# A change to a kernel

A Trainium2 kernel in raw Bass for eight cores. Each change is traced through the code before it is run; then its result is given, and at the end why.

## The inputs

The reference program's inputs, by name, type and shape, before any split over the cores:

~~~text
L0_attn_x: float32 [8, 2048, 2048]
L0_attn_rms_w: float32 [2048]
L0_attn_wq: float32 [2048, 2048]
L0_attn_bq: float32 [2048]
L0_attn_wk: float32 [2048, 2048]
L0_attn_bk: float32 [2048]
L0_attn_wv: float32 [2048, 2048]
L0_attn_bv: float32 [2048]
L0_attn_wo: float32 [2048, 2048]
L0_attn_bo: float32 [2048]
L0_ffn_wq_gate: int32 [5632, 2048]
L0_ffn_s_gate: float32 [5632]
L0_ffn_wq_up: int32 [5632, 2048]
L0_ffn_s_up: float32 [5632]
L0_ffn_wq_down: int32 [2048, 5632]
L0_ffn_s_down: float32 [2048]
~~~

## The kernel

This version passes the check below. Parts that the changes do not touch are left out, as marked.

~~~python
import numpy as np
import ml_dtypes
from contextlib import ExitStack
from types import SimpleNamespace
import concourse.bass as bass
import concourse.mybir as mybir
from concourse.bass_utils import run_bass_kernel_spmd
F32 = mybir.dt.float32
BF16 = mybir.dt.bfloat16
I32 = mybir.dt.int32
AF = mybir.ActivationFunctionType
ALU = mybir.AluOpType
AX = mybir.AxisListType
D, T, HID = 2048, 2048, 5632
NDC, NH, NHC = D // 128, D // 128, HID // 128
TF, QG = 1024, 256
EPS = 1e-5
NEG = -3.0e38
INV_SQRT_HD = 2.0 / np.sqrt(128.0)
UC = 64.0
class CFG:
    def __init__(self):
        self.D, self.T, self.HID = D, T, HID
        self.NDC, self.NH, self.NHC = NDC, NH, NHC
        self.QG = QG
        self.theta = 10000.0
FULL = CFG()
class Tally:
    def __init__(self, nc, es, name, step, book):
        self.sem = es.enter_context(nc.semaphore(name))
        self.step = step
        self.n = 0
        self.known = name in book
        self.when = book.setdefault(name, {})
    def up(self, *keys):
        self.n += self.step
        for k in keys:
            self.when[k] = self.n
        return self.sem, self.step
    def at(self, key):
        return self.sem, self.when[key] if self.known else 1
def build_once(book):
    nc = bass.Bass("TRN2", target_bir_lowering=False)
    c = SimpleNamespace()
    dt = lambda n, s, ty, k="ExternalInput": nc.dram_tensor(n, s, ty, kind=k).ap()
# ... lines 46 to 68 left out
    c.wg_sc = dt("wg_sc", [NHC * 128, NDC * 128], BF16, "Internal")
    c.wu_sc = dt("wu_sc", [NHC * 128, NDC * 128], BF16, "Internal")
    c.wd_sc = dt("wd_sc", [NDC * 128, NHC * 128], BF16, "Internal")
    c.aoD = dt("aoD", [D, T], BF16, "Internal")
    c.out = dt("out", [D, T], F32, "ExternalOutput")
    es = ExitStack()
    with es:
        sb = lambda n, s, ty: es.enter_context(nc.sbuf_tensor(n, s, ty))
        c.ones_bf = sb("ones_bf", [128, 128], BF16)
        c.ones_f = sb("ones_f", [16, 128], F32)
        c.zero_pt = sb("zero_pt", [128, 1], F32)
        c.tri = sb("tri", [128, 2, 128], BF16)
        c.sel = sb("sel", [128, 128], BF16)
        c.id16 = sb("id16", [16, 16], F32)
        c.km = sb("km", [16, 3], F32)
        c.qm = sb("qm", [16, 2], F32)
        c.uu = sb("uu", [16, 2], F32)
        c.dg = sb("dg", [16, 32], F32)
        c.ubs = sb("ubs", [128, 32], F32)
        c.ubp = sb("ubp", [128, 16], F32)
        c.s_bq = sb("s_bq", [128, NH], F32)
        c.s_bk = sb("s_bk", [128, NH], F32)
        c.s_bv = sb("s_bv", [128, NH], F32)
        c.s_bo = sb("s_bo", [128, NDC], F32)
        c.s_gam = sb("s_gam", [128, NDC], F32)
        c.s_sg = sb("s_sg", [128, NHC], F32)
        c.s_su = sb("s_su", [128, NHC], F32)
        c.s_sde = sb("s_sde", [128, NDC], F32)
        tal = lambda n, step=1: Tally(nc, es, n, step, book)
        S = SimpleNamespace()
        S.const_in = tal("const_in", 16)
        S.const_set = tal("const_set")
        S.pe = tal("pe_done")
        S.act = tal("act_done")
        S.dve = tal("dve_done")
        S.xq_in = [tal(f"xq_in{i}", 16) for i in range(NDC)]
        S.xb_in = [tal(f"xb_in{i}", 16) for i in range(2)]
        S.xp_in = [tal(f"xp_in{i}", 16) for i in range(2)]
        S.w_in4 = [[tal(f"w_in4{i}{j}", 16) for j in range(2)] for i in range(4)]
        S.raw_in = [[tal(f"raw_in{i}{j}", 16) for j in range(2)] for i in range(4)]
        S.kept = [[tal(f"kept{i}{j}", 16) for j in range(2)] for i in range(4)]
        S.y_in = [[tal(f"y_in{i}{j}", 16) for j in range(4)] for i in range(2)]
        S.y_out = [[tal(f"y_out{i}{j}", 16) for j in range(4)] for i in range(2)]
        S.pool = tal("pool_done")
        S.X_in = [tal(f"X_in{i}", 16) for i in range(NDC)]
        S.xs_in = [tal(f"xs_in{i}", 16) for i in range(2)]
        S.w_in = [tal(f"w_in{i}", 16) for i in range(4)]
        S.Y_in = [tal(f"Y_in{i}", 16) for i in range(NDC)]
        S.rope_in = [tal(f"rope_in{i}", 16) for i in range(2)]
        S.rq_in = [tal(f"rq_in{i}", 16) for i in range(2)]
        S.ao_out = [tal(f"ao_out{i}", 16) for i in range(2)]
        S.oc_out = [tal(f"oc_out{i}", 16) for i in range(2)]
        for p in range(2):
            with ExitStack() as ph:
                F = alloc_ffn(nc, ph, p)
                block = ph.enter_context(nc.Block())
                src, dst = (c.xT, c.R1) if p == 0 else (c.R2, c.out)
                f = Ffn(c, S, F, p, src, dst)
                block.tensor(f.pe)
                block.scalar(f.act)
                block.vector(f.dve)
                block.gpsimd(f.pool)
                block.sync(f.sp)
            if p == 0:
                with ExitStack() as ph:
                    A = alloc_attn(nc, ph)
                    block = ph.enter_context(nc.Block())
                    a = Attn(c, S, A)
                    block.tensor(a.pe)
                    block.scalar(a.act)
                    block.vector(a.dve)
                    block.gpsimd(a.pool)
                    block.sync(a.sp)
    return nc
def build_nc():
    book = {}
    build_once(book)
    return build_once(book)
NHP = NHC // 2
SLICE = NHP // 2
GW = SLICE * 128
B12, B21, B11, B22 = 0, 1, 2, 3
BANK = (B12, B21, B12, B11, B21, B11, B22)
BLOCKS = ("22", "11", "12", "21")
SUMS = {0: ("11", "12", 1), 3: ("11", "22", 1), 4: ("21", "22", 1), 5: ("12", "22", -1), 6: ("21", "11", -1)}
LAST_SUM = {"22": 5, "11": 6, "12": 5, "21": 6}
class Set:
    def __init__(self, n, ti, kind, sl, i):
        self.n, self.ti, self.kind, self.sl, self.i = n, ti, kind, sl, i
        self.nj = SLICE if kind == "d" else NDC // 2
        self.base = 4 if kind == "u" else 0
def all_sets():
    out = []
    for ti in range(T // TF):
        for sl in range(2):
            for hp in range(sl * SLICE, (sl + 1) * SLICE):
                out.append(Set(len(out), ti, "g", sl, hp))
                out.append(Set(len(out), ti, "u", sl, hp))
            for m in range(NDC // 2):
                out.append(Set(len(out), ti, "d", sl, m))
    return out
SETS = all_sets()
STORE = lambda s: s.i % 2 == 1
PER_TILE = len(SETS) // 2
DOWN = {(s.ti, s.sl, s.i): s.n for s in SETS if s.kind == "d"}
def before_in_bank(s):
    for q in reversed(SETS[:s.n]):
        if q.base == s.base:
            return q
    return None
BEFORE = [before_in_bank(s) for s in SETS]
def alloc_ffn(nc, ph, u):
    F = SimpleNamespace()
    base = nc.sbuf_base
    F.arena = ph.enter_context(nc.sbuf_tensor(f"f{u}_arena", [128, 209664 // 4], F32))
    at = lambda n, s, ty, off: nc.alloc_sbuf_tensor_at(f"f{u}_{n}", s, ty, offset=base + off)
    oX, oG = 0, 57344
    oW = oG + 78848
    oGT = oW + 13 * 2816
    oS = oGT + 16384
    oP = oS + 12288
    F.xf = [at(f"xf{k}", [128, NDC // 2, 512], BF16, oX + k * 8192) for k in range(7)]
    F.gf = [at(f"gf{k}", [128, SLICE, 512], BF16, oG + k * SLICE * 1024) for k in range(7)]
    F.wb = [[at(f"wb{b}{i}", [128, GW], BF16, oW + (j * 2 + i) * 2816) for i in range(2)]
            for j, b in enumerate(BLOCKS)]
    F.ws = {k: at(f"ws{k}", [128, GW], BF16, oW + (8 + j) * 2816) for j, k in enumerate(SUMS)}
    F.gt = [[at(f"gt{i}{b}", [128, 512], F32, oGT + (i * 4 + b) * 2048) for b in range(4)] for i in range(2)]
    F.s5 = at("s5", [128, 512], F32, oS)
    F.v = at("v", [128, 512], F32, oS + 2048)
    F.M = at("M", [128, TF], F32, oS + 4096)
    F.R = at("R", [128, TF], F32, oS + 8192)
    F.xp = [at(f"xp{i}", [128, TF], F32, oP + i * 4096) for i in range(2)]
    F.xb = [at(f"xb{i}", [128, TF], BF16, oP + i * 2048) for i in range(2)]
    F.sq = [at(f"sq{i}", [128, TF], BF16, oP + 4096 + i * 2048) for i in range(2)]
    F.tmp = F.xp[0]
    F.xq = [at(f"xq{i}", [128, TF], F32, oG + i * 4096) for i in range(NDC)]
    F.ps = ph.enter_context(nc.psum_tensor(f"f{u}_ps", [128, 8, 512], F32))
    return F
class Ffn:
    def __init__(self, c, S, F, p, src, dst):
        self.c, self.S, self.F, self.p, self.src, self.dst = c, S, F, p, src, dst
    def raw(self, s):
        return self.p == 0 and (s.ti == 0 or STORE(s))
    def keeps(self, s):
        return self.p == 0 and (s.ti == 1) == STORE(s)
    def granule(self, n, k):
        if k in SUMS:
            return self.F.ws[k][:, 0:SETS[n].nj * 128]
        return self.block(n, ("22", "11")[k - 1])
    def block(self, n, b):
        return self.F.wb[BLOCKS.index(b)][n % 2][:, 0:SETS[n].nj * 128]
    def block_hbm(self, n, b, kept):
        c, s = self.c, SETS[n]
        r, h = 2 * s.i + int(b[0]) - 1, int(b[1]) - 1
        if s.kind == "d":
            t = c.wd_sc if kept else c.wd_t
            o = (s.sl * 2 + h) * GW
        else:
            t = (c.wg_sc if kept else c.wg_t) if s.kind == "g" else (c.wu_sc if kept else c.wu_t)
            o = h * s.nj * 128
        return t[r * 128:(r + 1) * 128, o:o + s.nj * 128]
    def wait_block(self, e, n, b):
        S, p = self.S, self.p
        if n < 2:
            return
        i = BLOCKS.index(b)
        if i < 2:
            e.wait_ge(*S.pe.at(("m", p, n - 2, i + 1)))
        e.wait_ge(*S.dve.at(("sum", p, n - 2, LAST_SUM[b])))
        if self.keeps(SETS[n - 2]):
            e.wait_ge(*S.kept[i][n % 2].at(n - 2))
    def pe(self, e):
        c, S, F, p = self.c, self.S, self.F, self.p
        if p == 0:
            e.wait_ge(*S.const_set.at("ones"))
        for b in (B11, B22):
            for o in range(4):
                e.matmul(F.ps[:, b, o * 128:(o + 1) * 128], c.ones_bf[:], c.ones_bf[:], start=(o == 0), stop=(o == 3))
        for dc in range(NDC):
            self.pe_stats(e, 0, dc)
        for s in SETS:
            self.pe_set(e, s)
    def pe_stats(self, e, ti, dc):
        c, S, F, p = self.c, self.S, self.F, self.p
        if ti and dc == 0:
            u = SETS[DOWN[(0, 0, 0)] - 1].n
            for b in (B12, B21, B11, B22):
                e.wait_ge(*S.dve.at(("y", p, u, b)))
        if ti:
# ... lines 258 to 268 left out
    def pe_set(self, e, s):
        c, S, F, p = self.c, self.S, self.F, self.p
        n, q = s.n, BEFORE[s.n]
        first = s.i == s.sl * SLICE and s.kind != "d"
        for k in range(7):
# ... lines 274 to 284 left out
            if k == 5:
                e.wait_ge(*S.act.at(("v", p, n)))
            if k == 6:
                e.wait_ge(*S.dve.at(("x", p, n)))
            if k in SUMS:
                e.wait_ge(*S.dve.at(("sum", p, n, k)))
            elif self.raw(s):
                e.wait_ge(*S.act.at(("cv", n, BLOCKS[k - 1])))
            else:
                e.wait_ge(*S.w_in4[k - 1][n % 2].at((p, n)))
            w = self.granule(n, k)
            for j in range(s.nj):
                if s.kind == "g" and first and s.sl == 0 and k < 2:
                    e.wait_ge(*(S.dve if k else S.act).at(("xf", p, s.ti, j)))
                if s.kind == "d" and s.i == 0 and k == 0 and j == SLICE - 1:
                    e.wait_ge(*S.act.at(("hf", p, n - 1, 1)))
                if s.kind == "d" and s.i == 0 and k == 1 and j == SLICE - 1:
                    e.wait_ge(*S.dve.at(("hf", p, n - 1)))
                rhs = F.gf[k][:, j, :] if s.kind == "d" else F.xf[k][:, j, :]
                m = e.matmul(F.ps[:, bank, :], w[:, j * 128:(j + 1) * 128], rhs,
                             start=(j == 0 and k < 2), stop=(j == s.nj - 1), skip_group_check=(k > 1))
            m.then_inc(*S.pe.up(("m", p, n, k)))
            if k == 5 and s.kind == "d" and s.sl == 0 and s.ti == 0:
                for dc in (2 * s.i, 2 * s.i + 1):
                    self.pe_stats(e, 1, dc)
    def act(self, e):
        c, S, F, p = self.c, self.S, self.F, self.p
        for dc in range(NDC):
            e.wait_ge(*S.xq_in[dc].at(p))
            if dc >= 2:
                e.wait_ge(*S.pe.at(("st", p, 0, dc - 2)))
            e.activation(F.xb[dc % 2][:], F.xq[dc][:], AF.Copy).then_inc(*S.act.up(("xb", p, dc)))
        self.act_mean(e, 0)
        self.act_rstd(e, 0)
        if p == 0:
            for b in ("11", "12", "22", "21"):
                self.act_convert(e, 0, b)
        for j in range(NDC // 2):
            self.act_cast(e, 0, j, F.xq[j], F.xq[j + 8])
        for s in SETS:
            self.act_set(e, s)
        for h in range(4):
            e.wait_ge(*S.y_out[1][h].at((p, SETS[-1].n)))
            e.wait_ge(*S.y_out[0][h].at((p, SETS[-1].n - 1)))
    def act_mean(self, e, ti):
        c, S, F, p = self.c, self.S, self.F, self.p
        e.wait_ge(*S.pe.at(("st", p, ti, NDC - 1)))
        if ti:
            e.wait_ge(*S.dve.at(("xn", p, 0, NDC // 2 - 1)))
        e.activation(F.M[:], F.ps[:, 4:6, :].rearrange("p a b -> p (a b)"), AF.Copy, scale=1.0 / D).then_inc(
            *S.act.up(("mean", p, ti)))
    def act_rstd(self, e, ti):
        S, F, p = self.S, self.F, self.p
        e.wait_ge(*S.dve.at(("ve", p, ti)))
        e.activation(F.tmp[:], F.tmp[:], AF.Ln).then_inc(*S.act.up(("ln", p, ti)))
        e.wait_ge(*S.act.at(("ln", p, ti)))
        e.activation(F.R[:], F.tmp[:], AF.Exp, scale=-0.5).then_inc(*S.act.up(("rstd", p, ti)))
    def act_cast(self, e, ti, j, lo, hi):
        S, F, p = self.S, self.F, self.p
        e.wait_ge(*S.dve.at(("xn", p, ti, j)))
        e.activation(F.xf[4][:, j, :], lo[:, 0:512], AF.Copy)
        e.activation(F.xf[0][:, j, :], hi[:, 512:1024], AF.Copy).then_inc(*S.act.up(("xf", p, ti, j)))
    def act_convert(self, e, n, b):
        c, S, F, p = self.c, self.S, self.F, self.p
        w = self.block(n, b)
        i = BLOCKS.index(b)
        e.wait_ge(*S.raw_in[i][n % 2].at(n))
        e.activation(w, w, AF.Identity, bias=c.zero_pt[:]).then_inc(*S.act.up(("cv", n, b)))
        if self.keeps(SETS[n]):
            e.wait_ge(*S.act.at(("cv", n, b)))
            e.dma_start(self.block_hbm(n, b, True), w).then_inc(*S.kept[i][n % 2].up(n % PER_TILE, n))
    def act_set(self, e, s):
        c, S, F, p = self.c, self.S, self.F, self.p
        n = s.n
        ps = lambda b: F.ps[:, s.base + b, :]
        ahead = n + 1 if n + 1 < len(SETS) and self.raw(SETS[n + 1]) else None
        gt = F.gt[s.i % 2]
        prev = SETS[n - 1] if n else None
        if prev is not None and prev.kind == "u" and s.kind == "d":
            self.act_hidden(e, prev, 1)
        if n == PER_TILE:
            self.act_cast(e, 1, NDC // 2 - 1, F.xp[0], F.xp[1])
        e.wait_ge(*S.pe.at(("m", p, n, 0)))
        if n:
            e.wait_ge(*S.dve.at(("t", p, n - 1)))
        e.activation(F.s5[:], ps(B12), AF.Copy).then_inc(*S.act.up(("s5", p, n)))
        if prev is not None and prev.kind == "u" and s.kind != "d":
            self.act_hidden(e, prev, 1)
        if s.kind == "d" and s.ti == 0 and s.sl == 1 and s.i:
            self.act_cast(e, 1, s.i - 1, F.xp[0], F.xp[1])
        if prev is not None and prev.kind == "d":
            self.act_out(e, prev, (B11, B22))
        if s.kind == "g":
            self.act_silu(e, s, B12, 2)
        e.wait_ge(*S.pe.at(("m", p, n, 3)))
        if n:
            e.wait_ge(*S.dve.at(("x", p, n - 1)))
        e.activation(F.v[:], ps(B11), AF.Copy).then_inc(*S.act.up(("v", p, n)))
        if s.kind == "d" and s.ti == 0 and s.sl == 0:
            self.act_square(e, 2 * s.i)
            self.act_square(e, 2 * s.i + 1)
        if s.kind == "g" and s.ti == 0 and s.sl == 1 and s.i == SLICE:
            self.act_mean(e, 1)
        if ahead is not None:
            self.act_convert(e, ahead, "11")
        if s.kind == "g":
            self.act_silu(e, s, B21, 4)
        if ahead is not None:
            self.act_convert(e, ahead, "12")
        if s.kind == "g":
            self.act_silu(e, s, B11, 5)
        if ahead is not None:
            self.act_convert(e, ahead, "22")
        if s.kind == "d":
            self.act_out(e, s, (B12, B21))
        if s.kind == "u":
            self.act_hidden(e, s, 0)
        if s.kind == "g":
            self.act_silu(e, s, B22, 6)
        if ahead is not None:
            self.act_convert(e, ahead, "21")
        if s.kind == "u" and s.ti == 0 and s.sl == 1 and s.i == SLICE:
            self.act_rstd(e, 1)
        if n == len(SETS) - 1:
            self.act_out(e, s, (B11, B22))
    def act_square(self, e, dc):
        S, F, p = self.S, self.F, self.p
        e.wait_ge(*S.xb_in[dc % 2].at((p, dc)))
        if dc >= 2:
            e.wait_ge(*S.pe.at(("st", p, 1, dc - 2)))
        e.activation(F.sq[dc % 2][:], F.xb[dc % 2][:], AF.Square).then_inc(*S.act.up(("sq", p, 1, dc)))
    def act_silu(self, e, s, b, k):
        c, S, F, p = self.c, self.S, self.F, self.p
        r = 2 * s.i + (b == B21 or b == B22)
        e.wait_ge(*S.pe.at(("m", p, s.n, k)))
        if b == B21:
            e.wait_ge(*S.dve.at(("x", p, s.n)))
        if b == B12:
            if s.i >= s.sl * SLICE + 2:
                e.wait_ge(*S.dve.at(("hf", p, s.n - 3)))
            elif s.sl or s.ti:
                for h in range(4):
                    e.wait_ge(*S.y_out[0][h].at((p, self.last_down(s, 0))))
                    e.wait_ge(*S.y_out[1][h].at((p, self.last_down(s, 1))))
        e.activation(F.gt[s.i % 2][b][:], F.ps[:, s.base + b, :], AF.Silu, scale=c.s_sg[:, r:r + 1]).then_inc(
            *S.act.up(("y", p, s.n, b)))
    def last_down(self, s, par):
        n = DOWN[(s.ti, 0, 0)] if s.sl else DOWN[(s.ti - 1, 1, 0)]
        return n + 6 + par
    def act_hidden(self, e, s, h):
        S, F, p = self.S, self.F, self.p
        j = s.i % SLICE
        gt = F.gt[s.i % 2]
        e.wait_ge(*S.dve.at(("y", p, s.n, B22 if h else B11)))
        if s.i == s.sl * SLICE and (s.sl or s.ti) and h == 0:
            e.wait_ge(*S.pe.at(("m", p, self.last_down(s, 1), 4)))
        if h:
            e.activation(F.gf[0][:, j, :], gt[B22][:], AF.Copy).then_inc(*S.act.up(("hf", p, s.n, 1)))
        else:
            e.activation(F.gf[4][:, j, :], gt[B11][:], AF.Copy).then_inc(*S.act.up(("hf", p, s.n, 0)))
    def act_out(self, e, s, blocks):
        S, F, p = self.S, self.F, self.p
        for b in blocks:
            r, o = 2 * s.i + (b == B21 or b == B22), s.ti * TF + 512 * (b == B12 or b == B22)
            e.wait_ge(*S.dve.at(("y", p, s.n, b)))
            e.dma_start(self.dst[r * 128:(r + 1) * 128, o:o + 512], F.gt[s.i % 2][b][:]).then_inc(
                *S.y_out[s.i % 2][b].up((p, s.n)))
    def dve(self, e):
        c, S, F, p = self.c, self.S, self.F, self.p
        if p == 0:
            e.wait_ge(*S.const_in.at("last"))
            e.tensor_scalar(c.s_sde[:], c.s_sde[:], 0.5, None, ALU.mult).then_inc(*S.dve.up("sde"))
            e.wait_ge(*S.dve.at("sde"))
        for dc in range(NDC):
            e.wait_ge(*S.xq_in[dc].at(p))
            if dc >= 2:
                e.wait_ge(*S.pe.at(("st", p, 0, dc - 2)))
            e.tensor_mul(F.sq[dc % 2][:], F.xq[dc][:], F.xq[dc][:]).then_inc(*S.dve.up(("sq", p, 0, dc)))
        self.dve_var(e, 0)
        for k in (0, 3, 4, 5, 6):
            self.dve_sum(e, 0, k)
        for j in range(NDC // 2):
            self.dve_normal(e, 0, j, F.xq[j], F.xq[j + 8])
        for s in SETS:
            self.dve_set(e, s)
        self.dve_y(e, SETS[-1], B22, 6)
    def dve_var(self, e, ti):
        c, S, F, p = self.c, self.S, self.F, self.p
        e.wait_ge(*S.act.at(("mean", p, ti)))
        e.tensor_mul(F.tmp[:], F.M[:], F.M[:]).then_inc(*S.dve.up(("mm", p, ti)))
        e.wait_ge(*S.dve.at(("mm", p, ti)))
        e.scalar_tensor_tensor(F.tmp[:], F.ps[:, 6:8, :].rearrange("p a b -> p (a b)"), 1.0 / D, F.tmp[:],
                               ALU.mult, ALU.subtract).then_inc(*S.dve.up(("var", p, ti)))
        e.wait_ge(*S.dve.at(("var", p, ti)))
        e.tensor_scalar(F.tmp[:], F.tmp[:], EPS, None, ALU.add).then_inc(*S.dve.up(("ve", p, ti)))
    def dve_normal(self, e, ti, j, lo, hi):
        S, F, p = self.S, self.F, self.p
        if j == 0:
            e.wait_ge(*S.act.at(("rstd", p, ti)))
        for h, x in enumerate((lo, hi)):
            if ti:
                e.wait_ge(*S.xp_in[h].at((p, j)))
            e.tensor_sub(x[:], x[:], F.M[:]).then_inc(*S.dve.up(("xc%d" % h, p, ti, j)))
        for h, x in enumerate((lo, hi)):
            e.wait_ge(*S.dve.at(("xc%d" % h, p, ti, j)))
            e.tensor_mul(x[:], x[:], F.R[:]).then_inc(*S.dve.up(("xm%d" % h, p, ti, j), ("xn", p, ti, j)))
        e.wait_ge(*S.dve.at(("xn", p, ti, j)))
        r11, r12, r21, r22 = lo[:, 0:512], lo[:, 512:1024], hi[:, 0:512], hi[:, 512:1024]
        self.five_forms(e, F.xf, j, r11, r12, r21, r22).then_inc(*S.dve.up(("xf", p, ti, j)))
    def five_forms(self, e, f, j, r11, r12, r21, r22):
        e.tensor_sub(f[1][:, j, :], r21, r11)
        e.tensor_sub(f[2][:, j, :], r12, r22)
        e.tensor_add(f[3][:, j, :], r11, r22)
        e.tensor_add(f[5][:, j, :], r21, r22)
        return e.tensor_add(f[6][:, j, :], r11, r12)
    def dve_sum(self, e, n, k):
        c, S, F, p = self.c, self.S, self.F, self.p
        x, y, sign = SUMS[k]
        for b in (x, y):
            if self.raw(SETS[n]):
                e.wait_ge(*S.act.at(("cv", n, b)))
            else:
                e.wait_ge(*S.w_in4[BLOCKS.index(b)][n % 2].at((p, n)))
        if n:
            e.wait_ge(*S.pe.at(("m", p, n - 1, k)))
        e.tensor_tensor(self.granule(n, k), self.block(n, x), self.block(n, y),
                        ALU.add if sign > 0 else ALU.subtract).then_inc(*S.dve.up(("sum", p, n, k)))
    def dve_set(self, e, s):
        c, S, F, p = self.c, self.S, self.F, self.p
        n, q = s.n, BEFORE[s.n]
        ps = lambda b: F.ps[:, s.base + b, :]
        prev = SETS[n - 1] if n else None
        nxt = n + 1 if n + 1 < len(SETS) else None
        if prev is not None and prev.kind != "g":
            self.dve_y(e, prev, B22, 6)
        if prev is not None and prev.kind == "u" and s.kind == "d":
            self.dve_hidden(e, prev, 1)
        if n:
            for k in (4, 5, 6):
# ... lines 524 to 526 left out
        if q is not None:
            e.wait_ge(*(S.act if q.kind == "g" else S.dve).at(("y", p, q.n, B11)))
        elif s.kind == "u":
            e.wait_ge(*S.dve.at(("var", p, 0)))
        e.tensor_sub(ps(B11), ps(B21), F.s5[:]).then_inc(*S.dve.up(("t", p, n)))
        if prev is not None and prev.kind == "u" and s.kind != "d":
            self.dve_hidden(e, prev, 1)
        if s.kind != "g":
            self.dve_y(e, s, B12, 2)
        e.wait_ge(*S.act.at(("v", p, n)))
        if s.kind == "g":
            e.wait_ge(*S.act.at(("y", p, n, B12)))
        e.tensor_add(F.v[:], F.v[:], ps(B12)).then_inc(*S.dve.up(("w", p, n)))
        e.wait_ge(*S.dve.at(("w", p, n)))
        e.wait_ge(*S.pe.at(("m", p, n, 4)))
        if q is not None:
            e.wait_ge(*(S.act if q.kind == "g" else S.dve).at(("y", p, q.n, B22)))
        e.tensor_sub(ps(B22), F.v[:], ps(B21)).then_inc(*S.dve.up(("x", p, n)))
        if s.kind != "g":
            self.dve_y(e, s, B21, 4)
            if nxt is not None:
                self.dve_sum(e, nxt, 0)
            self.dve_y(e, s, B11, 5)
            if nxt is not None:
                self.dve_sum(e, nxt, 3)
        elif nxt is not None:
            self.dve_sum(e, nxt, 0)
            self.dve_sum(e, nxt, 3)
        if s.kind == "u":
            self.dve_hidden(e, s, 0)
        if s.kind == "g" and s.ti == 0 and s.sl == 1 and s.i == SLICE:
            self.dve_var(e, 1)
        if s.kind == "d" and s.ti == 0 and s.sl == 1:
            self.dve_normal(e, 1, s.i, F.xp[0], F.xp[1])
    def dve_y(self, e, s, b, k):
        c, S, F, p = self.c, self.S, self.F, self.p
        r = 2 * s.i + (b == B21 or b == B22)
        g = F.gt[s.i % 2][b]
        e.wait_ge(*S.pe.at(("m", p, s.n, k)))
        if s.kind == "u":
            e.wait_ge(*S.act.at(("y", p, s.n - 1, b)))
            e.scalar_tensor_tensor(g[:], F.ps[:, s.base + b, :], c.s_su[:, r:r + 1], g[:],
                                   ALU.mult, ALU.mult).then_inc(*S.dve.up(("y", p, s.n, b)))
        else:
            e.wait_ge(*S.y_in[s.i % 2][b].at((p, s.n)))
            e.scalar_tensor_tensor(g[:], F.ps[:, s.base + b, :], c.s_sde[:, r:r + 1], g[:],
                                   ALU.mult, ALU.add).then_inc(*S.dve.up(("y", p, s.n, b)))
    def dve_hidden(self, e, s, h):
        S, F, p = self.S, self.F, self.p
        j = s.i % SLICE
        gt = F.gt[s.i % 2]
        if h == 0:
            e.wait_ge(*S.dve.at(("y", p, s.n, B11)))
            if s.i == s.sl * SLICE and (s.sl or s.ti):
                e.wait_ge(*S.pe.at(("m", p, self.last_down(s, 1), 6)))
            e.tensor_sub(F.gf[1][:, j, :], gt[B21][:], gt[B11][:])
            e.tensor_add(F.gf[6][:, j, :], gt[B11][:], gt[B12][:]).then_inc(*S.dve.up(("hg", p, s.n)))
        else:
            e.wait_ge(*S.dve.at(("y", p, s.n, B22)))
            e.tensor_sub(F.gf[2][:, j, :], gt[B12][:], gt[B22][:])
            e.tensor_add(F.gf[3][:, j, :], gt[B11][:], gt[B22][:])
            e.tensor_add(F.gf[5][:, j, :], gt[B21][:], gt[B22][:]).then_inc(*S.dve.up(("hf", p, s.n)))
    def pool(self, e):
        c, S, F, p = self.c, self.S, self.F, self.p
        if p == 0:
            e.memset(c.ones_f[:], 1.0)
            e.memset(c.zero_pt[:], -128.0)
            e.memset(c.ones_bf[:], 1.0).then_inc(*S.const_set.up("ones"))
            self.pool_raw(e, 0)
            self.pool_raw(e, 1)
        for s in SETS:
            if s.n + 2 < len(SETS) and self.raw(SETS[s.n + 2]):
                self.pool_raw(e, s.n + 2)
            if s.ti == 0 and s.sl == 0 and s.n >= 2 * SLICE - 1 and s.n < 2 * SLICE + NDC // 2 - 1:
                self.pool_rows(e, s.n - 2 * SLICE + 1)
    def pool_rows(self, e, i):
        S, F, p = self.S, self.F, self.p
        for dc in (2 * i, 2 * i + 1):
            if dc >= 2:
                e.wait_ge(*S.pe.at(("st", p, 1, dc - 2)))
                e.wait_ge(*S.act.at(("sq", p, 1, dc - 2)))
            else:
                e.wait_ge(*S.act.at(("rstd", p, 0)))
                e.wait_ge(*S.dve.at(("xn", p, 0, NDC // 2 - 1)))
            e.dma_start(F.xb[dc % 2][:], self.src[dc * 128:(dc + 1) * 128, TF:2 * TF]).then_inc(
                *S.xb_in[dc % 2].up((p, dc)))
    def pool_raw(self, e, n):
        S, F, p = self.S, self.F, self.p
        for i, b in enumerate(BLOCKS):
            self.wait_block(e, n, b)
            e.dma_start(self.block(n, b), self.block_hbm(n, b, False)).then_inc(*S.raw_in[i][n % 2].up(n))
    def sp(self, e):
        c, S, F, p = self.c, self.S, self.F, self.p
        if p == 0:
            for d, s in ((c.s_bq, c.bq_col), (c.s_bk, c.bk_col), (c.s_bv, c.bv_col), (c.s_bo, c.bo_col),
                         (c.s_gam, c.gam_col), (c.s_sg, c.sg_col), (c.s_su, c.su_col),
                         (c.sel, c.sel_in), (c.id16, c.id_in)):
                e.dma_start(d[:], s).then_inc(*S.const_in.up(d.name))
            e.dma_start(c.tri[:], c.tri_in.rearrange("p (a b) -> p a b", a=2)).then_inc(*S.const_in.up("tri"))
            e.dma_start(c.s_sde[:], c.sd_col).then_inc(*S.const_in.up("last"))
        for dc in range(NDC):
            e.dma_start(F.xq[dc][:], self.src[dc * 128:(dc + 1) * 128, 0:TF]).then_inc(*S.xq_in[dc].up(p))
        for n in range(2):
            if not self.raw(SETS[n]):
                self.sp_weights(e, n)
        for s in SETS:
            if s.kind == "d":
                self.sp_blocks(e, s)
            if s.n + 2 < len(SETS) and not self.raw(SETS[s.n + 2]):
                self.sp_weights(e, s.n + 2)
    def sp_weights(self, e, n):
        S, F, p = self.S, self.F, self.p
        for i, b in enumerate(BLOCKS):
            self.wait_block(e, n, b)
            if n >= PER_TILE or p:
                e.wait_ge(*S.kept[i][n % 2].at(n % PER_TILE))
            e.dma_start(self.block(n, b), self.block_hbm(n, b, True)).then_inc(*S.w_in4[i][n % 2].up((p, n)))
    def sp_blocks(self, e, s):
        S, F, p = self.S, self.F, self.p
        src = self.dst if s.sl else self.src
        for b in (B12, B21, B11, B22):
            r, o = 2 * s.i + (b == B21 or b == B22), s.ti * TF + 512 * (b == B12 or b == B22)
            if s.i >= 2:
                e.wait_ge(*S.y_out[s.i % 2][b].at((p, s.n - 2)))
            elif b == B12:
                e.wait_ge(*S.dve.at(("hf", p, DOWN[(s.ti, s.sl, 0)] - 1)))
                e.wait_ge(*S.act.at(("hf", p, DOWN[(s.ti, s.sl, 0)] - 1, 1)))
            if s.sl:
                e.wait_ge(*S.y_out[s.i % 2][b].at((p, DOWN[(s.ti, 0, s.i)])))
            e.dma_start(F.gt[s.i % 2][b][:], src[r * 128:(r + 1) * 128, o:o + 512]).then_inc(
                *S.y_in[s.i % 2][b].up((p, s.n)))
        if s.ti == 0 and s.sl == 1:
            for h in range(2):
                if s.i:
                    e.wait_ge(*S.dve.at(("xf", p, 1, s.i - 1)))
                    e.wait_ge(*S.act.at(("xf", p, 1, s.i - 1)))
                else:
                    e.wait_ge(*S.act.at(("rstd", p, 1)))
                dc = s.i + 8 * h
                e.dma_start(F.xp[h][:], self.src[dc * 128:(dc + 1) * 128, TF:2 * TF]).then_inc(
                    *S.xp_in[h].up((p, s.i)))
NT = T // TF
NP = NH // 2
NPIECE = 48
LAG = 2
def alloc_attn(nc, ph):
    A = SimpleNamespace()
    base = nc.sbuf_base
    A.arena = ph.enter_context(nc.sbuf_tensor("a_arena", [128, ARENA // 4], F32))
    at = lambda n, s, ty, off: nc.alloc_sbuf_tensor_at("a_" + n, s, ty, offset=base + off)
    oK, oV = 0, 32768
    oQ = oV + 65536
    oX = oQ + 16384
    oW = oX + 32768
    oR = oW + 16384
    oST = oR + 4096
    oS = oST + 18432
    A.K = [at(f"K{i}", [128, T], BF16, oK + i * 4096) for i in range(NP)]
    A.V = [at(f"V{i}", [128, D], BF16, oV + i * 4096) for i in range(NDC)]
    A.Q = [at(f"Q{i}", [128, TF], BF16, oQ + i * 2048) for i in range(NP)]
    A.X = [at(f"X{i}", [128, TF], BF16, oX + i * 2048) for i in range(NDC)]
    A.W = [at(f"W{i}", [128, D], BF16, oW + i * 4096) for i in range(4)]
    A.ce = at("ce", [128, TF], BF16, oR)
    A.se = at("se", [128, TF], BF16, oR + 2048)
    A.xs_tmp = [at(f"xt{i}", [128, TF], BF16, oR + i * 2048) for i in range(2)]
    A.M = [at(f"M{i}", [128, TF], F32, oST + i * 4096) for i in range(NT)]
    A.R1 = [at(f"R{i}", [128, TF], F32, oST + 8192 + i * 4096) for i in range(NT)]
    A.RS = at("RS", [128, TF], BF16, oST + 16384)
    A.kf = [at(f"kf{i}", [128, TF], BF16, oS + i * 2048) for i in range(4)]
    A.rt = [at(f"rt{i}", [128, TF], BF16, oS + 8192 + i * 2048) for i in range(2)]
    A.xs = [at(f"xs{i}", [128, TF], BF16, oS + 12288 + i * 2048) for i in range(2)]
    A.sq = [at(f"sq{i}", [128, TF], BF16, oS + 16384 + i * 2048) for i in range(2)]
# ... lines 699 to 707 left out
    A.ps = ph.enter_context(nc.psum_tensor("a_ps", [128, 8, 512], F32))
    return A
ARENA = 32768 + 65536 + 16384 + 32768 + 16384 + 4096 + 18432 + 21504
class Item:
    def __init__(self, tt, i, g, kc, r, first, last):
        self.tt, self.i, self.g, self.kc, self.first, self.last = tt, i, g, kc, first, last
        self.diag = r is not None
        self.w0 = (r or 0) * 128
def items(tt):
    out = []
    for i in range(NP):
        for g in range(2):
            gq = 2 * tt + g
            order = [(4 * gq + r, r) for r in range(4)] + [(kc, None) for kc in range(4 * gq)]
            for n, (kc, r) in enumerate(order):
                out.append(Item(tt, i, g, kc, r, n == 0, n == len(order) - 1))
    return out
ITEMS = [items(tt) for tt in range(NT)]
PAIR_END = [[n for n, it in enumerate(ITEMS[tt]) if it.last] for tt in range(NT)]
class Attn:
    def __init__(self, c, S, A):
        self.c, self.S, self.A = c, S, A
    def pair_at(self, tt, n):
        return PAIR_END[tt].index(n) if n in PAIR_END[tt] else None
    def pe(self, e):
        c, S, A = self.c, self.S, self.A
        self.n_sq = 0
        self.pe_stats(e, 0, A.X, 0, NDC)
        for tt in range(NT):
            self.pe_kq(e, tt, "k")
            self.pe_kq(e, tt, "q")
            self.pe_v(e, tt)
            self.pe_softmax(e, tt)
        for tt in range(NT):
            self.pe_out(e, tt)
    def pe_stats(self, e, tt, src, lo, hi):
        c, S, A = self.c, self.S, self.A
        for dc in range(lo, hi):
            x = src[dc] if tt == 0 else src[dc % 2]
            e.wait_ge(*(S.X_in[dc].at(0) if tt == 0 else S.xs_in[dc % 2].at(dc)))
            for o in range(2):
# ... lines 749 to 756 left out
    def pe_kq(self, e, tt, which):
        c, S, A = self.c, self.S, self.A
        for i in range(NP):
            for ab in range(2):
                n = tt * NPIECE + (16 if which == "q" else 0) + i * 2 + ab
                if i:
                    e.wait_ge(*S.act.at(("f", tt, which, i - 1, ab)))
                elif which == "q":
                    e.wait_ge(*S.act.at(("f", tt, "k", NP - 1, ab)))
                elif tt:
                    e.wait_ge(*S.act.at(("p", tt - 1, len(ITEMS[tt - 1]) - 1)))
                e.wait_ge(*S.w_in[n % 4].at(n))
# ... lines 769 to 784 left out
    def pe_norm(self, e, tt, which, i, bank):
        c, S, A = self.c, self.S, self.A
        if i == 0 and tt == 0:
            e.wait_ge(*S.dve.at(("rs", 1)))
        if i == 0 and tt:
            e.wait_ge(*S.dve.at(("ao", tt - 1, 2 * NP - 1, 1)))
        e.wait_ge(*S.pool.at(("sq", self.n_sq)))
        for o in range(2):
            m = e.matmul(A.ps[0:16, bank + o, :], c.sel[:, i * 16:(i + 1) * 16],
                         A.sq[self.n_sq % 2][:, o * 512:(o + 1) * 512], start=(i == 0), stop=(i == NP - 1))
        m.then_inc(*S.pe.up(("sq", self.n_sq), (which + "n", tt, i)))
        self.n_sq += 1
    def pe_v(self, e, tt):
        c, S, A = self.c, self.S, self.A
        for cg in range(4):
            for pc in range(4):
                n = tt * NPIECE + 32 + cg * 4 + pc
                e.wait_ge(*S.w_in[n % 4].at(n))
                for tc in range(8):
                    if cg == 0 and pc == 0 and tc == 6:
                        self.pe_norm(e, tt, "q", NP - 1, 6)
                    if pc == 0:
                        if cg:
                            e.wait_ge(*(S.dve if tc % 2 else S.act).at(("v", tt, cg - 1, tc)))
                        elif tc < 4:
                            e.wait_ge(*S.act.at(("f", tt, "q", NP - 1, tc // 2)))
                        else:
# ... lines 812 to 825 left out
        c, S, A = self.c, self.S, self.A
# ... lines 827 to 853 left out
    def pe_values(self, e, tt, n):
        c, S, A = self.c, self.S, self.A
        it = ITEMS[tt][n]
        P = A.P[n % 4]
# ... lines 858 to 860 left out
        if n == 0:
            e.wait_ge(*S.act.at(("v", tt, 3, 6)))
            e.wait_ge(*S.dve.at(("v", tt, 3, 5)))
            e.wait_ge(*S.dve.at(("ubs", tt)))
        elif it.first:
            e.wait_ge(*S.dve.at(("pv", tt, self.pair_at(tt, n - 1), 1)))
        for h in range(2):
# ... lines 868 to 873 left out
    def pe_spread(self, e, tt, p, h):
        c, S, A = self.c, self.S, self.A
        e.wait_ge(*S.dve.at(("li", tt, p)))
        if h:
            e.wait_ge(*S.dve.at(("ao", tt, p, 0)))
        elif p:
            e.wait_ge(*S.dve.at(("ao", tt, p - 1, 1)))
        else:
            e.wait_ge(*S.dve.at(("v", tt, 3, 7)))
        e.matmul(A.ps[:, 7, :], c.ones_bf[h * 64:h * 64 + 1, :], A.li[h * 64:h * 64 + 1, :],
                 start=True, stop=True).then_inc(*S.pe.up(("sp", tt, p, h)))
    def pe_out(self, e, tt):
        c, S, A = self.c, self.S, self.A
        for doc in range(NDC):
            n = NT * NPIECE + tt * NDC + doc
            b = (doc % 2) * 2
            if doc >= 2:
                e.wait_ge(*S.dve.at(("oc", tt, doc - 2)))
            elif tt:
                e.wait_ge(*S.dve.at(("oc", tt - 1, NDC - 2 + doc)))
            else:
# ... lines 895 to 906 left out
    def act(self, e):
        for tt in range(NT):
            if tt == 0:
                self.act_stats(e, 0)
            self.act_kq(e, tt, "k")
            if tt == 0:
                self.act_stats(e, 1)
            self.act_kq(e, tt, "q")
            self.act_v(e, tt)
            self.act_softmax(e, tt)
    def act_stats(self, e, tt):
        c, S, A = self.c, self.S, self.A
# ... lines 919 to 930 left out
    def act_kq(self, e, tt, which):
        c, S, A = self.c, self.S, self.A
# ... lines 933 to 935 left out
        for i in range(NP):
            for ab in range(2):
                e.wait_ge(*S.pe.at((which, tt, i, ab)))
                if i >= 2:
                    e.wait_ge(*S.dve.at((which, tt, i - 2)))
                elif which == "q":
                    e.wait_ge(*S.dve.at(("k", tt, NP - 2 + i)))
                e.activation(A.kf[(i % 2) * 2 + ab][:], A.ps[:, 2 * ab:2 * ab + 2, :].rearrange("p a b -> p (a b)"),
                             AF.Identity, bias=bias[:, ab * 8 + i:ab * 8 + i + 1]).then_inc(
                    *S.act.up(("f", tt, which, i, ab)))
    def act_v(self, e, tt):
        c, S, A = self.c, self.S, self.A
        e.wait_ge(*S.dve.at(("u", tt)))
        e.activation(c.uu[:], c.uu[:], AF.Ln).then_inc(*S.act.up(("uln", tt)))
        e.wait_ge(*S.act.at(("uln", tt)))
        e.activation(c.uu[:], c.uu[:], AF.Exp, scale=0.5).then_inc(*S.act.up(("urt", tt)))
        for cg in range(4):
            for tc in range(0, 8, 2):
                e.wait_ge(*S.pe.at(("v", tt, cg, tc)))
                e.activation(A.V[tt * 8 + tc][:, cg * 512:(cg + 1) * 512], A.ps[:, tc, :], AF.Copy).then_inc(
                    *S.act.up(("v", tt, cg, tc)))
    def act_softmax(self, e, tt):
        c, S, A = self.c, self.S, self.A
        e.wait_ge(*S.dve.at(("ubp", tt)))
        e.wait_ge(*S.dve.at(("q", tt, NP - 1)))
        for n, it in enumerate(ITEMS[tt]):
            e.wait_ge(*S.pe.at(("s", tt, n)))
            if n >= 4:
                e.wait_ge(*S.pe.at(("pv", tt, n - 4)))
            sl = n % 2
            k = it.g * 8 + it.i
            e.activation(A.P[n % 4][:, :, it.w0:512], A.ps[:, 2 * sl:2 * sl + 2, it.w0:512], AF.Exp,
                         scale=INV_SQRT_HD, bias=c.ubp[:, k:k + 1]).then_inc(*S.act.up(("p", tt, n)))
    def dve(self, e):
        S = self.S
        for tt in range(NT):
            if tt == 0:
                self.dve_stats(e, 0)
                self.dve_xn(e, 0)
            self.dve_kq(e, tt, "k")
            if tt == 0:
                self.dve_stats(e, 1)
            self.dve_kq(e, tt, "q")
            self.dve_bound(e, tt)
            self.dve_v(e, tt)
            self.dve_softmax(e, tt)
        for tt in range(NT):
            self.dve_out(e, tt)
    def dve_stats(self, e, tt):
        c, S, A = self.c, self.S, self.A
# ... lines 986 to 1005 left out
    def dve_xn(self, e, tt):
        c, S, A = self.c, self.S, self.A
        e.wait_ge(*S.dve.at(("rs", tt)))
        for dc in range(NDC):
            e.wait_ge(*S.pool.at(("xc", tt, dc)))
            e.scalar_tensor_tensor(A.X[dc][:], A.xs_tmp[dc % 2][:], c.s_gam[:, dc:dc + 1], A.RS[:],
                                   ALU.mult, ALU.mult).then_inc(*S.dve.up(("xn", tt, dc)))
    def dve_kq(self, e, tt, which):
        c, S, A = self.c, self.S, self.A
        if which == "k":
            for k in range(2):
                e.wait_ge(*S.rope_in[k].at(tt))
            if tt:
                e.wait_ge(*S.pool.at(("bv", tt - 1, 2 * NP - 1, 1)))
        elif tt == 0:
            e.wait_ge(*S.dve.at(("rs", 1)))
        for i in range(NP):
            e.wait_ge(*S.act.at(("f", tt, which, i, 0)))
            if i or which == "q":
                e.wait_ge(*S.dve.at((which, tt, i - 1) if i else ("k", tt, NP - 1)))
            e.tensor_mul(A.rt[0][:], A.ce[:], A.kf[(i % 2) * 2][:]).then_inc(*S.dve.up((which + "c", tt, i)))
            e.wait_ge(*S.act.at(("f", tt, which, i, 1)))
            e.tensor_mul(A.rt[1][:], A.se[:], A.kf[(i % 2) * 2 + 1][:]).then_inc(*S.dve.up((which + "s", tt, i)))
            e.wait_ge(*S.dve.at((which + "s", tt, i)))
            dst = A.K[i][:, tt * TF:(tt + 1) * TF] if which == "k" else A.Q[i][:]
            e.tensor_add(dst, A.rt[0][:], A.rt[1][:]).then_inc(*S.dve.up((which, tt, i)))
    def dve_bound(self, e, tt):
        c, S, A = self.c, self.S, self.A
# ... lines 1034 to 1060 left out
        c, S, A = self.c, self.S, self.A
# ... lines 1062 to 1074 left out
        c, S, A = self.c, self.S, self.A
# ... lines 1076 to 1106 left out
    def dve_take(self, e, tt, p):
        c, S, A = self.c, self.S, self.A
        e.wait_ge(*S.pe.at(("pv", tt, PAIR_END[tt][p])))
        if p:
            e.wait_ge(*S.dve.at(("li", tt, p - 1)))
        e.tensor_copy(A.ls[:], A.ps[:, 6, :]).then_inc(*S.dve.up(("ls", tt, p)))
        if p >= 2:
            e.wait_ge(*S.pool.at(("bv", tt, p - 2, 1)))
        for h in range(2):
            e.tensor_copy(A.pv[p % 2][h][:], A.ps[:, 4 + h, :]).then_inc(*S.dve.up(("pv", tt, p, h)))
    def dve_out(self, e, tt):
        c, S, A = self.c, self.S, self.A
        for doc in range(NDC):
# ... lines 1120 to 1122 left out
            if doc >= 2:
                e.wait_ge(*S.oc_out[doc % 2].at((tt, doc - 2)))
            elif tt:
                e.wait_ge(*S.oc_out[doc % 2].at((tt - 1, NDC - 2 + doc)))
            e.scalar_tensor_tensor(A.oc[doc % 2][:], A.ps[:, b:b + 2, :].rearrange("p a b -> p (a b)"),
# ... lines 1128 to 1130 left out
        c, S, A = self.c, self.S, self.A
# ... lines 1132 to 1177 left out
    def pool_x(self, e, tt, dcs):
        c, S, A = self.c, self.S, self.A
        if tt:
            e.wait_ge(*S.pe.at(("v", tt - 1, 3, 7)))
        for dc in dcs:
            e.dma_start(A.X[dc][:], c.R1[dc * 128:(dc + 1) * 128, tt * TF:(tt + 1) * TF]).then_inc(
                *S.X_in[dc].up(tt))
    def pool_piece(self, e, n):
        c, S, A = self.c, self.S, self.A
        if n >= 4:
            e.wait_ge(*S.pe.at(("w", n - 4)))
        if n >= NT * NPIECE:
            m = (n - NT * NPIECE) % NDC
            src = c.wo_t
        else:
            k, m = (n % NPIECE) // 16, (n % NPIECE) % 16
            src = (c.wk_t, c.wq_t, c.wv_t)[k]
            if k < 2:
                m = (m % 2) * 8 + m // 2
        e.dma_start(A.W[n % 4][:], src[m * 128:(m + 1) * 128, :]).then_inc(*S.w_in[n % 4].up(n))
    def pool_square(self, e, src):
        S, A = self.S, self.A
        if self.m_sq >= 2:
            e.wait_ge(*S.pe.at(("sq", self.m_sq - 2)))
        e.tensor_mul(A.sq[self.m_sq % 2][:], src, src).then_inc(*S.pool.up(("sq", self.m_sq)))
        self.m_sq += 1
    def pool_centre(self, e, tt, dc):
        S, A = self.S, self.A
        if dc >= 2:
            e.wait_ge(*S.dve.at(("xn", tt, dc - 2)))
        e.tensor_sub(A.xs_tmp[dc % 2][:], A.X[dc][:], A.M[tt][:]).then_inc(*S.pool.up(("xc", tt, dc)))
    def pool_softmax(self, e, tt):
        c, S, A = self.c, self.S, self.A
        for dc in range(2 * NP + 2):
# ... lines 1212 to 1218 left out
            for h in range(2 if p >= 0 else 0):
                k = 2 * p + h
                hd = 2 * (p // 2) + h
                if k >= 2:
                    e.wait_ge(*S.ao_out[h].at((tt, k - 2)))
                elif tt:
                    e.wait_ge(*S.ao_out[h].at((tt - 1, 4 * NP - 2 + k)))
                e.wait_ge(*S.dve.at(("ao", tt, p, h)))
# ... lines 1227 to 1229 left out
        c, S, A = self.c, self.S, self.A
# ... lines 1231 to 1245 left out
    def sp(self, e):
        c, S, A = self.c, self.S, self.A
        for tt in range(NT):
            if tt == 0:
                e.wait_ge(*S.dve.at(("xn", 0, NDC - 1)))
            else:
                e.wait_ge(*S.dve.at(("xn", tt, NDC - 1)))
            for k, (buf, src) in enumerate(((A.ce, c.ce_t), (A.se, c.se_t))):
                e.dma_start(buf[:], src[:, tt * TF:(tt + 1) * TF]).then_inc(*S.rope_in[k].up(tt))
            if tt:
                e.wait_ge(*S.pe.at(("v", tt, 3, 7)))
# ... lines 1257 to 1267 left out
        for tt in range(NT):
            for doc in range(NDC):
                if doc >= 2:
                    e.wait_ge(*S.dve.at(("oc", tt, doc - 2)))
                elif tt:
                    e.wait_ge(*S.dve.at(("oc", tt - 1, NDC - 2 + doc)))
                else:
# ... lines 1275 to 1289 left out
    def sp_keep(self, e, tt, doc):
        c, S, A = self.c, self.S, self.A
        e.wait_ge(*S.dve.at(("oc", tt, doc)))
        e.dma_start(c.R2[doc * 128:(doc + 1) * 128, tt * TF:(tt + 1) * TF], A.oc[doc % 2][:]).then_inc(
            *S.oc_out[doc % 2].up((tt, doc)))
def prep_inputs(cfg, x_core, rms_w, wq, bq, wk, bk, wv, bv, wo, bo,
                wg, sg, wu, su, wd, sd):
    D, T, HID = cfg.D, cfg.T, cfg.HID
    NDC, NH, NHC = cfg.NDC, cfg.NH, cfg.NHC
# ... lines 1299 to 1301 left out
    def tile_in_out(w):
        nin, nout = w.shape[0] // 128, w.shape[1] // 128
        return np.ascontiguousarray(
            w.reshape(nin, 128, nout, 128).transpose(2, 1, 0, 3).reshape(nout * 128, nin * 128))
    def tile_quant(w):
        nout, nin = w.shape[0] // 128, w.shape[1] // 128
        return np.ascontiguousarray(
            w.reshape(nout, 128, nin, 128).transpose(0, 3, 2, 1).reshape(nout * 128, nin * 128))
    def tile_down(w):
        return np.ascontiguousarray(
            w.reshape(16, 128, 2, 11, 2, 128).transpose(0, 5, 2, 4, 3, 1).reshape(16 * 128, HID))
# ... lines 1313 to 1329 left out
    def tile_v(w):
        return np.ascontiguousarray(
            w.reshape(4, 4, 128, 4, 512).transpose(3, 0, 2, 1, 4).reshape(4 * 4 * 128, 4 * 512))
# ... lines 1333 to 1375 left out
~~~

## The check

Each version is built for the chip and then run in the instruction-level simulator with its race detector on. The run must end, and the outputs must be finite and agree with the reference within bounds. A version can fail by a data race, a semaphore race, a deadlock, NaN or inf, wrong values, a read of memory that it has not written, or a refusal by the build. The simulator fills memory that was never written with NaN and refuses most reads of bytes that still belong to an earlier tile.

## Change 1, to the kernel above

~~~diff
--- before.py
+++ after.py
@@ -107,8 +107,8 @@
         S.w_in4 = [[tal(f"w_in4{i}{j}", 16) for j in range(2)] for i in range(4)]
         S.raw_in = [[tal(f"raw_in{i}{j}", 16) for j in range(2)] for i in range(4)]
         S.kept = [[tal(f"kept{i}{j}", 16) for j in range(2)] for i in range(4)]
-        S.y_in = [[tal(f"y_in{i}{j}", 16) for j in range(4)] for i in range(2)]
-        S.y_out = [[tal(f"y_out{i}{j}", 16) for j in range(4)] for i in range(2)]
+        S.y_in = [[tal(f"y_in{i}{j}", 16) for j in range(2)] for i in range(2)]
+        S.y_out = [[tal(f"y_out{i}{j}", 16) for j in range(2)] for i in range(2)]
         S.pool = tal("pool_done")
         S.X_in = [tal(f"X_in{i}", 16) for i in range(NDC)]
         S.xs_in = [tal(f"xs_in{i}", 16) for i in range(2)]
@@ -192,7 +192,9 @@
     F.wb = [[at(f"wb{b}{i}", [128, GW], BF16, oW + (j * 2 + i) * 2816) for i in range(2)]
             for j, b in enumerate(BLOCKS)]
     F.ws = {k: at(f"ws{k}", [128, GW], BF16, oW + (8 + j) * 2816) for j, k in enumerate(SUMS)}
-    F.gt = [[at(f"gt{i}{b}", [128, 512], F32, oGT + (i * 4 + b) * 2048) for b in range(4)] for i in range(2)]
+    F.gt = [[at(f"gt{i}{b}", [128, 512], F32, oGT + (i * 4 + (1, 2, 0, 3)[b]) * 2048) for b in range(4)]
+            for i in range(2)]
+    F.rows = [[at(f"rows{i}{h}", [128, 1024], F32, oGT + (i * 2 + h) * 4096) for h in range(2)] for i in range(2)]
     F.s5 = at("s5", [128, 512], F32, oS)
     F.v = at("v", [128, 512], F32, oS + 2048)
     F.M = at("M", [128, TF], F32, oS + 4096)
@@ -323,7 +325,7 @@
             self.act_cast(e, 0, j, F.xq[j], F.xq[j + 8])
         for s in SETS:
             self.act_set(e, s)
-        for h in range(4):
+        for h in range(2):
             e.wait_ge(*S.y_out[1][h].at((p, SETS[-1].n)))
             e.wait_ge(*S.y_out[0][h].at((p, SETS[-1].n - 1)))
     def act_mean(self, e, ti):
@@ -373,7 +375,7 @@
         if s.kind == "d" and s.ti == 0 and s.sl == 1 and s.i:
             self.act_cast(e, 1, s.i - 1, F.xp[0], F.xp[1])
         if prev is not None and prev.kind == "d":
-            self.act_out(e, prev, (B11, B22))
+            self.act_out(e, prev, 1)
         if s.kind == "g":
             self.act_silu(e, s, B12, 2)
         e.wait_ge(*S.pe.at(("m", p, n, 3)))
@@ -396,7 +398,7 @@
         if ahead is not None:
             self.act_convert(e, ahead, "22")
         if s.kind == "d":
-            self.act_out(e, s, (B12, B21))
+            self.act_out(e, s, 0)
         if s.kind == "u":
             self.act_hidden(e, s, 0)
         if s.kind == "g":
@@ -406,7 +408,7 @@
         if s.kind == "u" and s.ti == 0 and s.sl == 1 and s.i == SLICE:
             self.act_rstd(e, 1)
         if n == len(SETS) - 1:
-            self.act_out(e, s, (B11, B22))
+            self.act_out(e, s, 1)
     def act_square(self, e, dc):
         S, F, p = self.S, self.F, self.p
         e.wait_ge(*S.xb_in[dc % 2].at((p, dc)))
@@ -423,7 +425,7 @@
             if s.i >= s.sl * SLICE + 2:
                 e.wait_ge(*S.dve.at(("hf", p, s.n - 3)))
             elif s.sl or s.ti:
-                for h in range(4):
+                for h in range(2):
                     e.wait_ge(*S.y_out[0][h].at((p, self.last_down(s, 0))))
                     e.wait_ge(*S.y_out[1][h].at((p, self.last_down(s, 1))))
         e.activation(F.gt[s.i % 2][b][:], F.ps[:, s.base + b, :], AF.Silu, scale=c.s_sg[:, r:r + 1]).then_inc(
@@ -442,13 +444,12 @@
             e.activation(F.gf[0][:, j, :], gt[B22][:], AF.Copy).then_inc(*S.act.up(("hf", p, s.n, 1)))
         else:
             e.activation(F.gf[4][:, j, :], gt[B11][:], AF.Copy).then_inc(*S.act.up(("hf", p, s.n, 0)))
-    def act_out(self, e, s, blocks):
+    def act_out(self, e, s, h):
         S, F, p = self.S, self.F, self.p
-        for b in blocks:
-            r, o = 2 * s.i + (b == B21 or b == B22), s.ti * TF + 512 * (b == B12 or b == B22)
-            e.wait_ge(*S.dve.at(("y", p, s.n, b)))
-            e.dma_start(self.dst[r * 128:(r + 1) * 128, o:o + 512], F.gt[s.i % 2][b][:]).then_inc(
-                *S.y_out[s.i % 2][b].up((p, s.n)))
+        r = 2 * s.i + h
+        e.wait_ge(*S.dve.at(("y", p, s.n, B22 if h else B11)))
+        e.dma_start(self.dst[r * 128:(r + 1) * 128, s.ti * TF:(s.ti + 1) * TF], F.rows[s.i % 2][h][:]).then_inc(
+            *S.y_out[s.i % 2][h].up((p, s.n)))
     def dve(self, e):
         c, S, F, p = self.c, self.S, self.F, self.p
         if p == 0:
@@ -568,7 +569,7 @@
             e.scalar_tensor_tensor(g[:], F.ps[:, s.base + b, :], c.s_su[:, r:r + 1], g[:],
                                    ALU.mult, ALU.mult).then_inc(*S.dve.up(("y", p, s.n, b)))
         else:
-            e.wait_ge(*S.y_in[s.i % 2][b].at((p, s.n)))
+            e.wait_ge(*S.y_in[s.i % 2][b == B21 or b == B22].at((p, s.n)))
             e.scalar_tensor_tensor(g[:], F.ps[:, s.base + b, :], c.s_sde[:, r:r + 1], g[:],
                                    ALU.mult, ALU.add).then_inc(*S.dve.up(("y", p, s.n, b)))
     def dve_hidden(self, e, s, h):
@@ -644,17 +645,17 @@
     def sp_blocks(self, e, s):
         S, F, p = self.S, self.F, self.p
         src = self.dst if s.sl else self.src
-        for b in (B12, B21, B11, B22):
-            r, o = 2 * s.i + (b == B21 or b == B22), s.ti * TF + 512 * (b == B12 or b == B22)
+        for h in range(2):
+            r = 2 * s.i + h
             if s.i >= 2:
-                e.wait_ge(*S.y_out[s.i % 2][b].at((p, s.n - 2)))
-            elif b == B12:
+                e.wait_ge(*S.y_out[s.i % 2][h].at((p, s.n - 2)))
+            elif h == 0:
                 e.wait_ge(*S.dve.at(("hf", p, DOWN[(s.ti, s.sl, 0)] - 1)))
                 e.wait_ge(*S.act.at(("hf", p, DOWN[(s.ti, s.sl, 0)] - 1, 1)))
             if s.sl:
-                e.wait_ge(*S.y_out[s.i % 2][b].at((p, DOWN[(s.ti, 0, s.i)])))
-            e.dma_start(F.gt[s.i % 2][b][:], src[r * 128:(r + 1) * 128, o:o + 512]).then_inc(
-                *S.y_in[s.i % 2][b].up((p, s.n)))
+                e.wait_ge(*S.y_out[s.i % 2][h].at((p, DOWN[(s.ti, 0, s.i)])))
+            e.dma_start(F.rows[s.i % 2][h][:], src[r * 128:(r + 1) * 128, s.ti * TF:(s.ti + 1) * TF]).then_inc(
+                *S.y_in[s.i % 2][h].up((p, s.n)))
         if s.ti == 0 and s.sl == 1:
             for h in range(2):
                 if s.i:
~~~

### Trace

**Step 1. The hunks.**
- `build_once`: `y_in` and `y_out` shrink from 2×4 to 2×2 semaphores.
- `alloc_ffn`: `gt` blocks are permuted inside their 16 KiB; `rows[i][h]`, [128, 1024] fp32, is laid over them.
- `act`: the closing waits run over h in 0..1.
- `act_set`: three `act_out` calls take a half, 1, 0, 1.
- `act_silu`: its `y_out` waits run over two halves.
- `act_out`: one DMA of a 128×1024 row replaces two of 128×512.
- `dve_y`: the `y_in` index becomes `b == B21 or b == B22`.
- `sp_blocks`: two row loads replace four block loads, with their waits.

**Step 2. Byte layout.** With `B12, B21, B11, B22 = 0, 1, 2, 3`, the tuple `(1, 2, 0, 3)[b]` puts B11 at 0, B12 at 2048, B21 at 4096 and B22 at 6144, plus 8192·i. `rows[i][h]` starts at `(i * 2 + h) * 4096`: for i=0 at 0 and 4096, for i=1 at 8192 and 12288. So row 0 is B11 then B12, and row 1 is B21 then B22. The old DRAM offset was 512 for B12 or B22 and 0 otherwise, and the row was `2 * s.i + (b == B21 or b == B22)`. The new transfer writes columns `ti*1024..` of row 2i+h, so B11 lands at 0 and B12 at 512. Each block meets its old address. The end is 16384 bytes after `oGT`, exactly `oS`; there is no growth.

**Step 3. Does the store of row 0 see both blocks finished?** `act_out(s, 0)` waits only for `("y", p, n, B11)`. In `dve_set` for a down set the order is `dve_y(B12, 2)`, `dve_y(B21, 4)`, `dve_y(B11, 5)`, and B22 comes in the next set, or after the loop for the last. All increment the one `dve` tally by 1. The Trainium skill's PSUM page calls the VectorE queue strict FIFO and says that engine-attached updates fire on completion. Reaching B11's count therefore includes B12's increment, and B22's includes B21's. Both rows are whole when read. The bytes are written under `gt` or by the load under `rows`, and read under the other name; the addresses coincide by step 2.

**Step 4. Does the load reach VectorE in time?** `sp_blocks` increments `y_in[i%2][h]`; `dve_y` waits on index False for B12 and B11 and True for B21 and B22, the right rows. A Python bool indexes the list. The first trip, n=22 in tile 0, gives p=0 count 16 for parity 0; n=23 gives 16 for parity 1; n=24 gives 32 for parity 0. One DMA per semaphore is in flight: the load for n=24 waits for `y_out[0][h]` of 22, and that store waited for VectorE to finish that row, so also for VectorE's waits on the old count. The DMA page's warning about two DMAs filling one count is not met here. Across slices, n=52 (i=0) waits for `hf` of set 51, a later VectorE count than every wait of set 28.

**Step 5. Overwriting row buffers.** For i ≥ 2 each row waits for the store of the same row two sets earlier. For i=0 and i=1, `elif h == 0` waits for both `hf` marks of the last up set; the h=1 load follows that wait on the same issuing queue. VectorE's `hf` is behind its readings of all four blocks, and ScalarE's `("hf", ..., 1)` is behind its B11 copy. So the last gate/up readers in both parities have finished. In the opposite direction, the first two gate sets after a down run wait in `act_silu`'s B12 branch for both halves of both parities at `last_down`. For slice 1 these are sets 28 and 29 (i=6 and 7). The half-1 store of 29 is issued by `self.act_out(e, prev, 1)` in set 30, above `act_silu(e, s, B12, 2)` in the same function, so the wait does not precede its own store. The later Silu blocks follow on that queue.

**Step 6. DRAM.** In slice 1 the row is loaded from `dst` after `y_out[s.i % 2][h].at((p, DOWN[(s.ti, 0, s.i)]))`. For i=3 that is n=25, whose single store wrote exactly these 1024 columns. The slice 1 store overwrites them only after `dve_y`, which waited on the load. The semaphore could not have passed the level ambiguously: stores of one parity and half are serialised through the loads, and across the slice through `act_silu`'s waits.

**Step 7. Can the later wait in `act_out(s, 0)` deadlock?** ScalarE formerly waited here for y B12 and y B21; it now waits for y B11. Between these two, VectorE runs `dve_sum(e, nxt, 0)`, with `SUMS[0]` being 11 and 12. Where the next set is raw, that wants `cv(n+1, "11")` and `cv(n+1, "12")`; `act_convert` for "11", "12" and "22" all stand above the new call. The "21" conversion stands below it, but `dve_sum(nxt, 3)` uses 11 and 22 and in any case follows y B11. Where the next set is not raw, its weights were queued by SP at iteration n−1, ahead of `sp_blocks(n)`, and rest on earlier sets.

**Step 8. The PE side of that wait.** y B11 needs `("m", p, n, 5)`. Product 5 waits for `v` of n, issued above, and `("sum", p, n, 5)`, whose source conversions finished in set n−1. The statistics matmuls for tile 1 follow the increment for k=5, and their squares are issued before `act_out`. Lines 274 to 284 and 524 to 526 are left out; nothing about them is assumed beyond the printed products. No printed dependency points to ScalarE work below the new wait.

**Step 9. SP and tightened loads.** The row 1 load of n now needs the whole row 1 store of n−2, issued in `act_set(n-1)` after `s5`. B21 formerly did not need B22's store. Does set n−1 need SP's load for n? Its y blocks use loads for n−1, and SP queued those before. At n=24, the store of row 1 of 22 is issued in set 23, using 23's product 0 and VectorE's tail of 22. Weights for 24 were queued at iteration 22, by Pool in pass 0 and by SP in pass 1, so there is no loop. In slice 1 of tile 0, the SP wait for `("xf", p, 1, s.i - 1)` on ScalarE is met in set i by `act_cast`, above the new wait; VectorE's `dve_normal` for i stands after y B11.

**Step 10. The tail and legality.** The last set is i=7, parity 1, and n−1 is parity 0; both halves of each are waited for after `act_out(e, s, 1)`. Every old use of index 2 or 3 in the printed code was rewritten. The transfers are plain fp32 [128, 1024] copies on SP and ScalarE with equal shapes, 4096 contiguous bytes per partition, legal for HWDGE. The left-out attention lines cannot be inspected for `y_in` or `y_out`.

**Step 11. Weighing.** No fault survived. The riskiest new access is the row 0 store, which covers B12 without naming it; VectorE's issue of `dve_y(e, s, B12, 2)` before `dve_y(e, s, B11, 5)` on a FIFO engine closes it. The next risk, the later ScalarE wait, is closed by the conversions "11" and "12" standing above it. The forecast is a pass.

Verdict before the run: it passes the check (chance of passing: 92 in 100).

### Result

The version read memory that it had not written, or went out of bounds.

~~~text
RuntimeError: Attempt to read data for sbuf tensor f0_gt00_70 (id: 54) accessed memory that's potentially conflicting with
  - f0_rows00_78 (line 184, 
~~~

## Trying a fix

The message refuses a read through `f0_gt00_70` (id 54): it touches bytes that `f0_rows00_78` holds; line 184 belongs to `rows00`, where the text is cut. `gt00` is parity 0, B12, at `oGT` + 2048, inside `rows00` (0 to 4095). The order that fits is set 22, the first down set: `sp_blocks` loads row 0 through `F.rows[0][0]`, then `dve_y(e, s, B12, 2)` reads `g[:]`. The change's `F.rows` line adds a second allocation over `gt`; equal addresses, as in step 2, do not pass ownership. `act_out` has the reverse slip: it reads `rows` after `dve_y` wrote `gt`. One allocation must serve load, update and store. Making `gt` column views of `rows` mends both rows, parities and directions, and keeps the whole-row transfers.

~~~diff
--- before.py
+++ after.py
@@ -193,7 +193,7 @@
             for j, b in enumerate(BLOCKS)]
     F.ws = {k: at(f"ws{k}", [128, GW], BF16, oW + (8 + j) * 2816) for j, k in enumerate(SUMS)}
-    F.gt = [[at(f"gt{i}{b}", [128, 512], F32, oGT + (i * 4 + (1, 2, 0, 3)[b]) * 2048) for b in range(4)]
+    F.rows = [[at(f"rows{i}{h}", [128, 1024], F32, oGT + (i * 2 + h) * 4096) for h in range(2)] for i in range(2)]
+    F.gt = [[F.rows[i][b % 2][:, (1, 0, 0, 1)[b] * 512:(1, 0, 0, 1)[b] * 512 + 512] for b in range(4)]
             for i in range(2)]
-    F.rows = [[at(f"rows{i}{h}", [128, 1024], F32, oGT + (i * 2 + h) * 4096) for h in range(2)] for i in range(2)]
     F.s5 = at("s5", [128, 512], F32, oS)
     F.v = at("v", [128, 512], F32, oS + 2048)
~~~

`b % 2` gives row 0 to B12 and B11 and row 1 to B21 and B22; the column tuple puts B12 and B22 second. Every byte stays where the change put it, now under one name, and no space is added. The users' `[:]` now slices a view, as `w[:, ...]` in `pe_set` already does. Fewer semaphores and the merged stores were not reached before set 22; the counts and order recounted hold, so a pass is likely. Chance of passing: 90 in 100.

The patched version passed the check.

The pass bears out the diagnosis of separate tensors. The patch alters no address, wait or transfer: the program does the same work as the failing version, so it quiets the check's ownership rule and adds no order. It gives up nothing of the change, whose row transfers and halved semaphore set stay. The store direction was not tested alone, and the patched version was not run on a chip.

## Why change 1 failed

The rule is in the check's text: the simulator "refuses most reads of bytes that still belong to an earlier tile". The runs show it applied by tensor, not by address. In the passing kernel each block was loaded, updated and stored under its one `gt` name.

The waits order the accesses and the engines see only addresses, so by the code this fault would not harm a chip.

The trace in hindsight. Step 3 went wrong. It wrote: "The bytes are written under `gt` or by the load under `rows`, and read under the other name; the addresses coincide by step 2." It met the deciding fact and closed it on equal addresses, without setting it against the check's own sentence about bytes of an earlier tile.

Step 4 repeated the assumption: it followed the load into `dve_y` and checked the semaphore's index and counts, not the tensor names. Step 11's "No fault survived" was therefore false, and it ranked the row 0 store as the riskiest access for ordering alone.

The printed evidence was enough: two `at(...)` calls make distinct tensors, `sp_blocks` writes one and `dve_y` reads the other with no write under `gt` between them. The layout, counts and waits in steps 2 and 4 to 9 hold as far as the printed lines go, and the patched version passes with them unchanged.

To carry over. When a change lays a second separately allocated SBUF tensor over bytes already in use, check for each read that the same tensor last wrote those bytes; matching addresses and sound waits do not meet this simulator's ownership rule, whereas slices of one tensor do.
